# A change to a kernel

A Trainium2 kernel in Tile for eight cores. Each change is traced through the code before it is run; then its result is given, and at the end why.

## The inputs

From the reference program:

~~~python
kernel_name = 'mk_prb_d2_jaxref_r8_40acb0'
~~~

The reference program's inputs, by name, type and shape, before any split over the cores:

~~~text
L0_attn_x: bfloat16 [4, 512, 128]
L0_attn_W_disp: bfloat16 [128, 256]
L0_attn_W_val: bfloat16 [128, 128]
L0_attn_rel_pos_emb: bfloat16 [64, 16]
L0_attn_W_strain: bfloat16 [16, 16]
L0_attn_W_pos: bfloat16 [16, 16]
L0_attn_W_bond: bfloat16 [16, 1]
L0_attn_W_dmg: bfloat16 [16, 16]
L0_attn_b_dmg: bfloat16 [16]
L0_attn_W_dmg_out: bfloat16 [16, 1]
L0_attn_b_dmg_out: bfloat16 [1]
L0_attn_W_cproj: bfloat16 [128, 128]
L0_ffn_scale: bfloat16 [128]
L0_ffn_gate_w: bfloat16 [16, 128]
L0_ffn_gate_b: bfloat16 [16]
L0_ffn_mlp1_w: bfloat16 [16, 256, 128]
L0_ffn_mlp1_b: bfloat16 [16, 256]
L0_ffn_mlp2_w: bfloat16 [16, 128, 128]
L0_ffn_mlp2_b: bfloat16 [16, 128]
L1_attn_w_qkv: bfloat16 [128, 384]
L1_attn_w_out: bfloat16 [128, 128]
L1_ffn_rw1: bfloat16 [128, 512]
L1_ffn_rb1: bfloat16 [512]
L1_ffn_rw2: bfloat16 [512, 8]
L1_ffn_rb2: bfloat16 [8]
L1_ffn_W1: bfloat16 [8, 128, 512]
L1_ffn_b1: bfloat16 [8, 512]
L1_ffn_W2: bfloat16 [8, 512, 128]
L1_ffn_b2: bfloat16 [8, 128]
~~~

## The kernel

This version passes the check below. Parts that the changes do not touch are left out, as marked.

~~~python
from concourse import mybir
import concourse.bass as bass
from concourse.libnrt import PhysicalAddress, get_dma_mask_from_physical, logical_to_physical_core_id
AF = mybir.ActivationFunctionType
ALU = mybir.AluOpType
AX = mybir.AxisListType
ET = mybir.EngineType
BF = mybir.dt.bfloat16
F32 = mybir.dt.float32
I32 = mybir.dt.int32
PSUM = bass.MemoryType.PSUM
T = 512
W = 64
NH = 8
NEG = -1.0e30
# ... lines 16 to 22 stand in the diff
    return {
        "L0_attn_x": (batch, None, None),
        "L0_attn_W_disp": (None, "hbm"),
        "L0_attn_W_val": (None, "hbm"),
        "L0_attn_W_cproj": ("hbm", None),
        "L0_ffn_mlp1_w": ("hbm", None, None),
        "L0_ffn_mlp1_b": ("hbm", None),
        "L0_ffn_mlp2_w": ("hbm", None, None),
        "L0_ffn_mlp2_b": ("hbm", None),
    }
def kernel(tc, ins, outs):
    nc = tc.nc
    with (
# ... lines 36 to 46 stand in the diff
    base = arm.logical - arm.logical % 8
    return PhysicalAddress.from_phys(logical_to_physical_core_id(base + rank, arm.node_id_4), node_id=arm.node_id_4)
def _send(cc, dst, src, sem, arm, rank):
    pa = _peer(arm, rank)
    mask = get_dma_mask_from_physical(arm.pa.phys, pa.phys)
    cc.remote_dma(dst, src, remote_sem=sem, pid=pa.pnc, routing_id=pa.rid, dma_engine_mask=mask)
    return bin(mask).count("1")
def _body(tc, nc, I, out, sb, ps, recv, gath, cc):
    half_v = nc.vector.partition_id() % 2
    half_s = nc.sync.partition_id() % 2
    valD = nc.dram_tensor("valD", [(W - 1) + T, VE], BF)
    rD = nc.dram_tensor("rD", [8, T], BF)
    x1D = nc.dram_tensor("x1D", [T, 128], F32)
    def t_(shape, dt, name, **kw):
        return sb.tile(shape, dt, name=name, **kw)
    def pm(dt=F32, n=512):
        return ps.tile([128, n], dt, name="pm", tag="pm", bufs=2)
    q0, q1 = nc.sync, nc.scalar
    x_sb = t_([128, 4, 128], BF, "x_sb")
    q0.dma_start(out=x_sb[:], in_=I("L0_attn_x")[0].rearrange("(k p) c -> p k c", p=128))
# ... lines 67 to 69 left out
    q1.dma_start(out=wstr[:], in_=I("L0_attn_W_strain")[:, :].unsqueeze(0).to_broadcast([8, 16, 16]))
    wdmg = t_([128, 16], BF, "wdmg")
    q1.dma_start(out=wdmg[:], in_=I("L0_attn_W_dmg")[:, :].unsqueeze(0).to_broadcast([8, 16, 16]))
    vecs = t_([128, 3], BF, "vecs")
    q0.dma_start(out=vecs[:, 0:1], in_=I("L0_attn_W_bond")[:, :].unsqueeze(0).to_broadcast([8, 16, 1]))
    q0.dma_start(out=vecs[:, 1:2], in_=I("L0_attn_W_dmg_out")[:, :].unsqueeze(0).to_broadcast([8, 16, 1]))
    q0.dma_start(out=vecs[:, 2:3], in_=I("L0_attn_b_dmg")[:].unsqueeze(0).unsqueeze(2).to_broadcast([8, 16, 1]))
    wpos = t_([16, 8, 16], BF, "wpos")
    q0.dma_start(out=wpos[:], in_=I("L0_attn_W_pos")[:, :].unsqueeze(1).to_broadcast([16, 8, 16]))
    rel = t_([64, 16], BF, "rel")
    q0.dma_start(out=rel[:], in_=I("L0_attn_rel_pos_emb")[:, :])
    wval = t_([128, 64], BF, "wval")
    q0.dma_start(out=wval[:], in_=I("L0_attn_W_val")[:, :])
    bdo = t_([128, 1], BF, "bdo")
    q0.dma_start(out=bdo[:], in_=I("L0_attn_b_dmg_out")[:].unsqueeze(0).to_broadcast([128, 1]))
    gw = t_([16, 128], BF, "gw")
    q0.dma_start(out=gw[:], in_=I("L0_ffn_gate_w")[:, :])
    gb = t_([128, 16], BF, "gb")
    q0.dma_start(out=gb[:], in_=I("L0_ffn_gate_b")[:].unsqueeze(0).to_broadcast([128, 16]))
    fsc = t_([128, 1], BF, "fsc")
    q0.dma_start(out=fsc[:], in_=I("L0_ffn_scale")[:].unsqueeze(1))
    m1 = t_([128, 1024], BF, "m1")[:].rearrange("p (a b) -> p a b", a=8)
    q0.dma_start(out=m1, in_=I("L0_ffn_mlp1_w")[:, :, :].rearrange("e (i two) c -> i e two c", two=2)[:, :, 0, :])
    b1r = t_([8, 256], BF, "b1r")
    q0.dma_start(out=b1r[:], in_=I("L0_ffn_mlp1_b")[:, :])
    m2 = t_([128, 1024], BF, "m2")[:].rearrange("p (a b) -> p a b", a=8)
    q0.dma_start(out=m2, in_=I("L0_ffn_mlp2_w")[:, :, :].rearrange("e o i -> o e i"))
    b2r = t_([8, 128], BF, "b2r")
    q0.dma_start(out=b2r[:], in_=I("L0_ffn_mlp2_b")[:, :])
    wcp = t_([64, 128], BF, "wcp")
    q0.dma_start(out=wcp[:], in_=I("L0_attn_W_cproj")[:, :])
    wqkv = t_([128, 384], BF, "wqkv")
    q0.dma_start(out=wqkv[:], in_=I("L1_attn_w_qkv")[:, :])
    wout = t_([128, 128], BF, "wout")
    q0.dma_start(out=wout[:], in_=I("L1_attn_w_out")[:, :])
    rw1 = t_([128, 512], BF, "rw1")
    q0.dma_start(out=rw1[:], in_=I("L1_ffn_rw1")[:, :])
    rw2 = t_([128, 4, 8], BF, "rw2")
    q0.dma_start(out=rw2[:], in_=I("L1_ffn_rw2")[:, :].rearrange("(k p) e -> p k e", p=128))
    bias1 = t_([36, 128], BF, "bias1")
    q0.dma_start(out=bias1[0:32, :], in_=I("L1_ffn_b1")[:, :].rearrange("e (k f) -> (e k) f", f=128))
    q0.dma_start(out=bias1[32:36, :], in_=I("L1_ffn_rb1")[:].rearrange("(k f) -> k f", f=128))
    rb2 = t_([1, 8], BF, "rb2")
    q0.dma_start(out=rb2[:], in_=I("L1_ffn_rb2")[:].unsqueeze(0))
    fb2 = t_([8, 128], BF, "fb2")
    q0.dma_start(out=fb2[:], in_=I("L1_ffn_b2")[:, :])
    ident = t_([128, 128], BF, "ident")
    mask8 = t_([128, 8], BF, "mask8")
    nhalf = t_([128, 4], F32, "nhalf")
# ... lines 119 to 203 left out
    q0.dma_start(out=valD[0:63, :], in_=zer[0:63, :])
# ... lines 205 to 210 left out
        return bass.AP(tensor=a.tensor, offset=a.offset + t + 1 + d, ap=[list(a.ap[0]), [1, n_d], [1, n_t]])
    def s_diff(t0, nt, d0, nd, pool):
# ... lines 213 to 215 left out
        g_ = t_([128, 2048], BF, "G", bufs=3)
        G = g_[:].rearrange("p (d t) -> p d t", d=nd)
# ... lines 218 to 256 left out
    def s_bond(t0, nt, d0, nd, pre):
        lo = max(0, 64 - nd - d0) if t0 == 0 else 0
        if t0 == 384:
            G = pre
        else:
            g_ = t_([128, 2048], BF, "G", bufs=3)
            G = g_[:].rearrange("p (d t) -> p d t", d=nd)
        if lo:
            nc.vector.memset(G[:, :, 0:lo], 0.0)
        nc.scalar.activation(G[:, :, lo:], pre[:, :, lo:], AF.Gelu)
        return G
    def stream(t0, nt, ds, nd, lb, ld, radd=False):
# ... lines 269 to 274 left out
    Dl = {}
    def seg_banks():
        return (ps.tile([128, 512], F32, name="lb", tag="lb"), ps.tile([128, 512], F32, name="ld", tag="ld"))
    def softhead(g, lb, ld, half=None, d0=0, d1=W):
# ... lines 279 to 285 left out
        else:
            o = Dl[g][:].rearrange("p (c x) -> p c x", c=2)[:, :, half * 256:(half + 1) * 256]
            nc.vector.scalar_tensor_tensor(o, tz[:].rearrange("p (c x) -> p c x", c=2), -5.0,
                                           lb[:].rearrange("p (c x) -> p c x", c=2), ALU.mult, ALU.add)
    mpart = {}
    def softmax_part(d0, d1):
        m = t_([128, 8], F32, f"mp{d0}")
        nc.vector.tensor_reduce(m[:], Dl[2][:, d0 * 8:d1 * 8].rearrange("p (d h) -> p h d", h=8), AX.X, ALU.max)
        mpart[d0] = m
    def soft_early():
        L = Dl[2][:, 128:512]
        nc.vector.tensor_tensor(L.rearrange("p (d h) -> p d h", h=8), L.rearrange("p (d h) -> p d h", h=8),
                                mpart[16][:].unsqueeze(1).to_broadcast([128, 48, 8]), ALU.subtract)
    def soft_early_w():
        w_ = t_([128, 1024], BF, "Wt", bufs=2)
        nc.scalar.activation(w_[:, 128:512], Dl[2][:, 128:512], AF.Exp)
        return w_
    def soft_late(w_):
# ... lines 304 to 306 left out
        nc.vector.tensor_tensor(L[:, 0:16, :], Dl[2][:, 0:128].rearrange("p (d h) -> p d h", h=8),
                                m[:, 0, :].unsqueeze(1).to_broadcast([128, 16, 8]), ALU.subtract)
        nc.vector.tensor_tensor(L[:, 16, :], mpart[16][:], m[:, 0, :], ALU.subtract)
        nc.scalar.activation(w_[:, 512:648], L[:].rearrange("p a b -> p (a b)"), AF.Exp)
    def soft_w(g, exp=True):
        ks = ((0, 1), (2,))[g]
        n = len(ks)
        L = Dl[g][:, 0:512 * n].rearrange("p (c d h) -> p c d h", c=n, h=8)
        if g == 0:
            nc.vector.tensor_tensor(L[0:64, 0], L[0:64, 0], cm[:].unsqueeze(2).to_broadcast([64, W, 8]), ALU.add)
        m = t_([128, 2, 8], F32, "m", bufs=2)
        for c in range(n):
            nc.vector.tensor_reduce(m[:, c, :], L[:, c].rearrange("p d h -> p h d"), AX.X, ALU.max)
            nc.vector.tensor_tensor(L[:, c], L[:, c], m[:, c, :].unsqueeze(1).to_broadcast([128, W, 8]), ALU.subtract)
        w_ = t_([128, 1024], BF, "Wt", bufs=2)
        if not exp:
            return w_
# ... lines 324 to 335 stand in the diff
        PR = PR or t_([128, 32, VE], BF, "PR", bufs=2)
        for u in us_ or range(nq):
            n = 32 // nq
            us = slice(u * n, u * n + n)
            ds = slice(q * 32 + u * n, q * 32 + u * n + n)
            (eng or nc.vector).tensor_tensor(PR[:, us].rearrange("p d (e h) -> p d e h", e=9),
                                    vw[k][:, ds].rearrange("p d (e h) -> p d e h", e=9),
                                    w3[:, ds].unsqueeze(2).to_broadcast([128, n, 9, 8]), ALU.mult)
        return PR
    def soft_av(pav, PR, q, d0=0, d1=32):
        for d in range(d0, d1):
            nc.tensor.matmul(pav[:, 0:VE], ident[:], PR[:, d, :], start=(q == 0 and d == 0), stop=(q == 1 and d == 31))
    def soft_at(pav):
        ri = t_([128, 8], F32, "ri", bufs=2)
        nc.vector.reciprocal(ri[:], pav[:, 64:72])
        at = t_([128, 64], BF, "at0", bufs=2)
        nc.vector.tensor_tensor(at[:].rearrange("p (h e) -> p e h", h=8),
                                pav[:, 0:64].rearrange("p (e h) -> p e h", e=8),
                                ri[:].unsqueeze(1).to_broadcast([128, 8, 8]), ALU.mult)
        pat = pm(BF, 128)
        nc.tensor.transpose(pat[0:64, 0:128], at[:], ident[:])
        return pat
    def soft_atTc(pat):
        atT = t_([64, 128], BF, "atT", bufs=2)
        nc.vector.tensor_copy(atT[:], pat[0:64, 0:128])
        return atT
    def soft_atT(pat):
        return soft_pc(soft_atTc(pat))
    def soft_pc(atT):
        pc = pm()
        nc.tensor.matmul(pc[:, 0:128], atT[:], wcp[:], start=True, stop=True)
        return pc
    def soft_part(pc, k):
        nc.vector.tensor_tensor(part[:, k, :], pc[:, 0:128], ffo[:, k, :], ALU.add)
        nc.gpsimd.tensor_tensor(xx[:, k, :], xx[:, k, :], part[:, k, :], ALU.add)
    def soft_sum(w3, k):
        pav = pm()
        for q in range(2):
            PR = None
            for u in range(2):
                PR = soft_pr(w3, k, q, 2, PR, (u,))
                soft_av(pav, PR, q, u * 16, u * 16 + 16)
        return pav
    part = t_([128, 4, 128], BF, "part")
    ffo = t_([128, 4, 128], F32, "ffo")
    xx = t_([128, 4, 128], F32, "xx")
    def pair_half(hf):
        lb, ld = seg_banks()
# ... lines 384 to 388 left out
    def chunk_stream(k, ds, banks):
        lb, ld = banks
# ... lines 391 to 399 left out
    q0.dma_start(out=valD[63:, :].rearrange("(k p) f -> p k f", p=128), in_=vsb[:])
    vw = []
    def load_vw(k):
        v = t_([128, W, VE], BF, "vw", bufs=2)
        src = bass.AP(tensor=valD[:, :].tensor, offset=k * 128 * VE, ap=[[VE, 128], [1, W * VE]])
        q0.dma_start(out=v[:].rearrange("p a b -> p (a b)"), in_=src)
# ... lines 406 to 439 left out
    ge = t_([128, 4, 16], F32, "ge")
# ... lines 441 to 459 left out
    q0.dma_start(out=rD[:, :], in_=rT[:])
    m1T = t_([128, 8, 128], BF, "m1T")
    m2T = t_([128, 8, 128], BF, "m2T")
    for src, dst, sc_ in ((m1, m1T, 1.0), (m2, m2T, 4.0)):
# ... lines 464 to 475 left out
        q0.dma_start(out=rbc[:], in_=rD[q * 4:q * 4 + 4, :].unsqueeze(0).to_broadcast([128, 4, T]))
# ... lines 477 to 502 left out
    def l1_consts():
# ... lines 504 to 507 left out
        nc.gpsimd.affine_select(out=mask16[:], in_=mask16[:], pattern=[[8, 16]], compare_op=ALU.is_ge,
                                fill=0.0, base=7, channel_multiplier=-1)
    mask16 = t_([128, 16], BF, "mask16")
    xo = t_([128, 256], BF, "xo")
# ... lines 512 to 518 left out
    def moe_consts():
        pb = pm(BF, 128)
        nc.tensor.transpose(pb[:, 0:36], bias1[:], ident[0:36, 0:36])
        nc.vector.tensor_scalar(nbT[:], pb[:, 0:36], -1.0, None, ALU.mult)
# ... lines 523 to 525 left out
        for e in range(8):
            if e not in SA:
                nc.gpsimd.tensor_copy(bsel[:, e, :, e], bT[:, e * 4:e * 4 + 4])
    def moe_consts2():
        nc.vector.memset(one1[:], 1.0)
        pcr = pm()
        for f in range(4):
            nc.tensor.matmul(pcr[0:1, 0:8], bT[:, 32 + f:33 + f], rw2[:, f, :], start=(f == 0), stop=(f == 3))
        nc.vector.tensor_tensor(cR[:], pcr[0:1, 0:8], rb2[:], ALU.add)
    def moe_bias():
        pce = pm()
        for e in range(8):
            for f in range(4):
                nc.tensor.matmul(pce[:, 0:8], w2[e // 4][:, e % 4, f, :], bsel[:, e, f, :], start=(e == 0 and f == 0), stop=(e == 7 and f == 3))
        cET = t_([128, 8], BF, "cET")
        nc.vector.tensor_copy(cET[:], pce[:, 0:8])
        return cET
    def moe_bias2(cET):
        pct = pm(BF, 128)
# ... lines 545 to 646 stand in the diff
    gates = [t_([128, 8], F32, f"gate{j}") for j in range(2)]
    qm = {}
    def xs(tl):
        return xo[:, tl * 128:(tl + 1) * 128]
    def route_up_mm(tl):
        ph = pm()
        for f in range(4):
            nc.tensor.matmul(ph[:, f * 128:(f + 1) * 128], rw1[:, f * 128:(f + 1) * 128], xs(tl), start=True, stop=True)
        return ph
    def route_ev(ph):
        hr = t_([128, 4, 128], BF, "he", bufs=4)
        nc.vector.tensor_tensor(hr[:], ph[:].rearrange("p (a b) -> p a b", a=4),
                                nbT[:, 32:36].unsqueeze(2).to_broadcast([128, 4, 128]), ALU.max)
        return hr
    def route_up(tl):
        return route_ev(route_up_mm(tl))
    def route_score(hr):
        psc = pm()
        nc.tensor.matmul(psc[:, 0:8], one1[:], cR[:], start=True, stop=False)
        for f in range(4):
            nc.tensor.matmul(psc[:, 0:8], hr[:, f, :], rw2[:, f, :], start=False, stop=(f == 3))
        sc = t_([128, 8], F32, "sc", bufs=2)
        mx_ = t_([128, 8], F32, "mx1", bufs=2)
        zc = t_([128, 8], F32, "zc", bufs=2)
        nc.vector.tensor_copy(sc[:], psc[:, 0:8])
        nc.vector.max(mx_[:], sc[:])
        nc.vector.tensor_scalar(zc[:], sc[:], mx_[:, 0:1], None, ALU.subtract)
        return sc, mx_, zc
    def route_exp(zc, tanh):
        ge_ = t_([128, 8], F32, "ge1", bufs=2)
        if tanh:
            nc.scalar.activation(ge_[:], zc[:], AF.Tanh, scale=-0.5)
            nc.vector.tensor_scalar(ge_[:], ge_[:], 1.0, None, ALU.add)
            nc.vector.reciprocal(ge_[:], ge_[:])
            nc.vector.tensor_scalar(ge_[:], ge_[:], 2.0, -1.0, ALU.mult, ALU.add)
        else:
            nc.scalar.activation(ge_[:], zc[:], AF.Exp)
        return ge_
    def route_gate(tl, sc, mx_, ge_):
        gk = t_([128, 8], F32, "gk", bufs=2)
        nc.vector.scalar_tensor_tensor(gk[:], sc[:], mx_[:, 1:2], ge_[:], ALU.is_ge, ALU.mult)
        gs_ = t_([128, 1], F32, "gs1", bufs=2)
        nc.vector.reduce_sum(gs_[:], gk[:], AX.X)
        nc.vector.reciprocal(gs_[:], gs_[:])
        nc.vector.tensor_scalar(gates[tl][:], gk[:], gs_[:], None, ALU.mult)
    def route_gb(tl):
        gbf = t_([128, 8], BF, "gbf", bufs=2)
        nc.vector.tensor_copy(gbf[:], gates[tl][:])
        return gbf
    def route_gT(gbf):
        pgT = pm(BF, 128)
        nc.tensor.transpose(pgT[0:8, 0:128], gbf[:], ident[:])
        return pgT
    def route_gc(tl, pgT):
        nc.vector.tensor_copy(gT[:, tl * 128:(tl + 1) * 128], pgT[0:8, 0:128])
    def moe_up_mm(tl, e):
        ph = pm()
        for f in range(4):
            nc.tensor.matmul(ph[:, f * 128:(f + 1) * 128], w1[e // 4][:, e % 4, f * 128:(f + 1) * 128], xs(tl), start=True, stop=True)
        return ph
    def moe_ev(e, ph):
        he = t_([128, 4, 128], BF, "he", bufs=4)
        if e in SA:
            for f in range(4):
                nc.scalar.activation(he[:, f, :], ph[:, f * 128:(f + 1) * 128], AF.Relu, bias=pbT[:, e * 4 + f:e * 4 + f + 1])
            return he
        nc.vector.tensor_tensor(he[:], ph[:].rearrange("p (a b) -> p a b", a=4),
                                nbT[:, e * 4:e * 4 + 4].unsqueeze(2).to_broadcast([128, 4, 128]), ALU.max)
        return he
    def moe_down(e, he, tail=True):
        py = ps.tile([128, 512], F32, name="py", tag="ld") if tail else pm()
        for f in range(4):
            nc.tensor.matmul(py[:, 0:128], he[:, f, :], w2[e // 4][:, e % 4, f, :], start=(f == 0), stop=(f == 3))
        return py
    def moe_gate(tl, e, py):
        nc.vector.scalar_tensor_tensor(res[:, tl, :], py[:, 0:128], gates[tl][:, e:e + 1],
# ... lines 723 to 730 stand in the diff
    flag = t_([1, 1], I32, "flag")
    def bound():
        bm = t_([128, 128], BF, "bm")
        nc.gpsimd.memset(bm[:], 1.0)
        nc.gpsimd.affine_select(out=bm[:].rearrange("p (a b) -> p a b", b=8), in_=bm[:].rearrange("p (a b) -> p a b", b=8),
                                pattern=[[-8, 16], [0, 8]], compare_op=ALU.is_ge, fill=0.0, base=0, channel_multiplier=1)
        nc.gpsimd.affine_select(out=bm[:].rearrange("p (a b) -> p a b", b=8), in_=bm[:].rearrange("p (a b) -> p a b", b=8),
                                pattern=[[8, 16], [0, 8]], compare_op=ALU.is_ge, fill=0.0, base=7, channel_multiplier=-1)
        pg_ = pm()
        nc.tensor.matmul(pg_[:, 0:128], wqkv[:, 0:128], wqkv[:, 0:128], start=True, stop=True)
        nc.tensor.matmul(pg_[:, 128:256], wqkv[:, 128:256], wqkv[:, 128:256], start=True, stop=True)
        gq_ = t_([128, 128], F32, "tn")
        nc.vector.tensor_tensor(gq_[:], pg_[:, 0:128], bm[:], ALU.mult)
        nc.vector.tensor_tensor(gq_[:], pg_[:, 128:256], gq_[:], ALU.mult)
# ... lines 745 to 749 left out
    def bound2(rsum, bm32):
        pF = pm()
# ... lines 752 to 756 left out
        nc.vector.tensor_scalar(fl[:], fl[:], -1.0, 1.0, ALU.mult, ALU.add)
# ... lines 758 to 760 left out
    def s_tile():
        return ps.tile([128, 1024], F32, name="S", tag="D", bufs=2)
    def scores(kb, g, sub=None):
        n = N[g]
        nh = 1024 // n
        for h0_ in range(0, 16, nh):
            S = s_tile()
            for j in range(2):
                hs = slice(h0_ + j * nh // 2, h0_ + (j + 1) * nh // 2)
                o = S[:, j * 512:(j + 1) * 512]
                nc.tensor.matmul(o, kT[:, kb * 128:(kb + 1) * 128], qm[g][:, hs, :], start=True, stop=(sub is None))
                if sub is not None:
                    nc.tensor.matmul(o, sub[0], sub[1][:, hs, XS[g]], start=False, stop=True)
            nc.scalar.activation(PT_[0][:, h0_:h0_ + nh, kb, XS[g]], S[:].rearrange("p (h q) -> p h q", h=nh), AF.Exp, scale=SC)
    def zero_bank(t, n):
        nc.tensor.matmul(t[:, 0:n], zrow[:, 0:128], zrow[:, 0:n], start=True, stop=False, skip_group_check=True)
    def weighted(pO, tl, kbs):
        for kb in kbs:
            for h in range(16):
                nc.tensor.matmul(pO[:, tl * 256 + h * 9:tl * 256 + h * 9 + 9], PT_[0][:, h, kb, tl * 128:(tl + 1) * 128], va[:, kb, h, :],
                                 start=False, stop=False, skip_group_check=True)
    at = t_([128, 2, 128], BF, "at1")
    def normalise(tl, p):
        o = p[:, tl * 256:tl * 256 + 144].rearrange("p (h d) -> p h d", h=16)
        ri = t_([128, 16], F32, "ri1", bufs=2)
        nc.vector.reciprocal(ri[:], o[:, :, 8])
# ... lines 787 to 795 stand in the diff
                for j in range(2):
                    nc.tensor.matmul(S[0:n, j * 512:(j + 1) * 512], qm[g][:, hp * 2 + j, :], kT[:], start=True, stop=True)
                nc.vector.tensor_reduce(mq[0:n, i, hp * 2:hp * 2 + 2], S[0:n].rearrange("p (j k) -> p j k", j=2), AX.X, ALU.max)
            p_ = pm(BF, 128)
            nc.tensor.transpose(p_[0:16, 0:n], mq[0:n, i, :], ident[0:n, 0:n])
            nc.vector.tensor_copy(mT[:, XS[g]], p_[0:16, 0:n])
        nc.vector.tensor_tensor(mexp, mT[:].unsqueeze(1).to_broadcast([16, 16, 256]),
                                nident[0:16, 0:16].unsqueeze(2).to_broadcast([16, 16, 256]), ALU.mult)
# ... lines 804 to 810 stand in the diff
        pf = pm()
        p_ = pm(BF, 128)
        nc.tensor.transpose(p_[:, 0:128], at[:, tl, :], ident[:])
        aT = t_([128, 128], BF, "aT", bufs=2)
        nc.vector.tensor_copy(aT[:], p_[:, 0:128])
        nc.tensor.matmul(pf[:, 0:128], gT[:, tl * 128:(tl + 1) * 128], cE[:], start=True, stop=False)
        nc.tensor.matmul(pf[:, 0:128], aT[:], wout[:], start=False, stop=True)
        nc.vector.tensor_tensor(own[:, tl, :], pf[:, 0:128], res[:, tl, :], ALU.add)
# ... lines 819 to 830 stand in the diff
            if tl == 0:
                dst = out[:, hf * 128:(hf + 1) * 128, :].rearrange("b p c -> p b c")
            else:
                dst = out[:, 256:512, :].rearrange("b (p two) c -> two p b c", two=2)[hf]
            eng.dma_start(out=dst, in_=gath[tl][:, hf])
    def units(kb, g):
        nh = 1024 // N[g]
        return [(kb, g, h0_) for h0_ in range(0, 16, nh)]
    def score_mm(u):
        kb, g, h0_ = u
        nh = 1024 // N[g]
        S = s_tile()
        for j in range(2):
            nc.tensor.matmul(S[:, j * 512:(j + 1) * 512], kT[:, kb * 128:(kb + 1) * 128],
                             qm[g][:, h0_ + j * nh // 2:h0_ + (j + 1) * nh // 2, :], start=True, stop=True)
        return S
    def score_exp(u, S):
        kb, g, h0_ = u
        nh = 1024 // N[g]
        nc.scalar.activation(PT_[0][:, h0_:h0_ + nh, kb, XS[g]], S[:].rearrange("p (h q) -> p h q", h=nh), AF.Exp, scale=SC)
    SQ = []
    def score_fill(us, n=2):
        while us and len(SQ) < n:
            u = us.pop(0)
            SQ.append((u, score_mm(u)))
    def score_go(us):
        score_fill(us)
        if SQ:
            score_exp(*SQ.pop(0))
    PH, HE, PY = {}, {}, {}
    def um(j):
        PH[j] = moe_up_mm(j // 8, j % 8)
    def ev(j):
        HE[j] = moe_ev(j % 8, PH.pop(j))
    def dm(j, tail=True):
        PY[j] = moe_down(j % 8, HE.pop(j), tail)
    def gt(j):
        moe_gate(j // 8, j % 8, PY.pop(j))
# ... lines 869 to 887 left out
    va = t_([128, 4, 16, 9], BF, "va")
    kT = t_([128, T], BF, "m1")
    qm["A"] = t_([128, 16, 128], BF, "hs")
    w1, w2 = [], []
    def load_w1(q):
        w1.append(t_([128, 4, 512], BF, "hrs", bufs=2))
        q0.dma_start(out=w1[q][:], in_=I("L1_ffn_W1")[q * 4:q * 4 + 4, :, :].rearrange("e c f -> c e f"))
    def load_w2(q):
        w2.append(t_([128, 4, 4, 128], BF, "th", bufs=2))
        q0.dma_start(out=w2[q][:], in_=I("L1_ffn_W2")[q * 4:q * 4 + 4, :, :].rearrange("e (k f) o -> f e k o", f=128))
    load_w1(0)
    load_w2(0)
    for k, w3 in enumerate(w30):
        soft_part(soft_atT(soft_at(soft_sum(w3, k))), k)
# ... lines 902 to 914 left out
    def lg3(G, dmg, d0):
        s_logits(G, wd if dmg else wb, ld3 if dmg else lb3, d0, 16, 128)
# ... lines 917 to 919 left out
    def av2(PR, q, u):
        soft_av(pav, PR, q, u * 16, u * 16 + 16)
    with tc.manual_schedule(engines=ALL):
# ... lines 923 to 925 left out
        pre32 = s_pre(384, 128, 32, 16)
        G32, fs = diff3(32, True)
        softhead(1, *b2)
        exchange(0)
        lg3(G48, True, 48)
        B48 = s_bond(384, 128, 48, 16, pre48)
# ... lines 932 to 938 stand in the diff
        lg3(B48, False, 48)
        pre16 = s_pre(384, 128, 16, 16, None, (nc.vector, nc.gpsimd))
        w2_ = soft_w1b(w2_)
        w3 = w2_[:, 0:512].rearrange("p (d h) -> p d h", h=8)
        B32 = s_bond(384, 128, 32, 16, pre32)
        lg3(G32, True, 32)
        G0, fs0 = diff3(0, True)
# ... lines 946 to 1136 stand in the diff
    gather(1)
    store(1)
~~~

## The check

Each version is built for the chip and then run in the instruction-level simulator with its race detector on. The run must end, and the outputs must be finite and agree with the reference within bounds. A version can fail by a data race, a semaphore race, a deadlock, NaN or inf, wrong values, a read of memory that it has not written, or a refusal by the build. The simulator fills memory that was never written with NaN and refuses most reads of bytes that still belong to an earlier tile. Tile gives a tile its slot at its first write; tiles of one tag take their slots in the order in which the code first writes them, while other ready work may be reordered; a deadlock over slots is found when the kernel is built.

## Change 1, to the kernel above

~~~diff
--- before.py
+++ after.py
@@ -16,7 +16,7 @@
 EPS = 1e-5
 DB = 16
 VE = 72
-SA = (3, 5, 7)
+SA = (4, 6)
 SAFE_F2 = 32.0
 def input_shard_spec():
     batch = ("core_a", "core_b")
@@ -36,11 +36,11 @@
         tc.tile_pool(name="sb", bufs=1) as sb,
         tc.tile_pool(name="ps", bufs=1, space=PSUM) as ps,
     ):
-        recv = [sb.tile([128, 2, 128] if g == 0 else [128, 1, 128], BF, name=f"recv{g}") for g in range(3)]
+        recv = [sb.tile([128, 2, 128], BF, name=f"recv{g}") for g in range(2)]
         gath = [sb.tile([128, 2, 4, 128], BF, name=f"gath{j}") for j in range(2)]
         for g in gath:
             nc.vector.memset(g[:].rearrange("p a b c -> p (a b c)").bitcast(F32), 0.0)
-        with tc.collective(replica_groups=[list(range(8))], sems=5,
+        with tc.collective(replica_groups=[list(range(8))], sems=4,
                            shared_outs=[r[:] for r in recv + gath]) as cc:
             _body(tc, nc, lambda n: ins[n], outs[0], sb, ps, recv, gath, cc)
 def _peer(arm, rank):
@@ -324,12 +324,12 @@
         nc.scalar.activation(w_[:, 0:512 * n], Dl[g][:, 0:512 * n], AF.Exp)
         return [w_[:, c * 512:(c + 1) * 512].rearrange("p (d h) -> p d h", h=8) for c in range(n)]
     def soft_w1b(w_):
-        z = Dl[1][:, 0:512]
+        z = Dl[1][:, 0:256]
         nc.scalar.activation(z, z, AF.Tanh, scale=-0.5)
         nc.vector.tensor_scalar(z, z, 1.0, None, ALU.add)
         return w_
-    def soft_wh(w_, q):
-        z, o = Dl[1][:, q * 256:q * 256 + 256], w_[:, q * 256:q * 256 + 256]
+    def soft_wh(w_):
+        z, o = Dl[1][:, 0:256], w_[:, 0:256]
         nc.vector.reciprocal(z, z)
         nc.vector.tensor_scalar(o, z, 2.0, -1.0, ALU.mult, ALU.add)
     def soft_pr(w3, k, q, nq, PR=None, us_=None, eng=None):
@@ -545,102 +545,61 @@
         nc.tensor.transpose(pct[0:8, 0:128], cET[:], ident[:])
         nc.vector.tensor_tensor(cE[:], pct[0:8, 0:128], fb2[:], ALU.add)
     xT = {}
-    def l1_x1(k):
-        x1 = t_([128, 128], F32, "x1", bufs=2)
-        nc.vector.tensor_tensor(x1[:], xx[:, k, :], recv[k // 2 + k // 3][:, k if k < 2 else 0, :], ALU.add)
-        s_ = t_([128, 6], F32, "st1", bufs=2)
-        m_ = t_([128, 2], F32, "mv1", bufs=2)
-        nc.vector.bn_stats(s_[:], x1[:])
-        nc.vector.bn_aggr(m_[:], s_[:])
-        e_ = t_([128, 1], F32, "ep1", bufs=2)
-        nc.vector.tensor_scalar(e_[:], m_[:, 1:2], EPS, None, ALU.add)
-        r_ = t_([128, 1], F32, "rs1", bufs=2)
-        nc.gpsimd.tensor_tensor(r_[:], e_[:], nhalf[:, 0:1], ALU.pow)
-        q0.dma_start(out=x1D[k * 128:(k + 1) * 128, :], in_=x1[:])
-        if k == 1:
-            q0.dma_start(out=x1o[:, 0, :], in_=x1D[bass.ds(half_s * 128, 128), :])
-        elif k > 1:
-            q0.dma_start(out=x1o[(k - 2) * 64:(k - 1) * 64, 1, :],
-                         in_=x1D[k * 128:(k + 1) * 128, :].rearrange("(p two) c -> two p c", two=2)[bass.ds(half_s, 1)])
-        return x1, m_, r_
-    def l1_xn(k, x1, m_, r_):
-        x_ = t_([128, 128], BF, "xn1", bufs=2)
-        nc.vector.tensor_scalar(x_[:], x1[:], m_[:, 0:1], r_[:], ALU.subtract, ALU.mult)
-        pT = pm(BF, 128)
-        nc.tensor.transpose(pT[:, 0:128], x_[:], ident[:])
-        return pT
-    def l1_xT(k, pT):
-        if k == 0:
-            xT[0] = t_([128, 2, 128], BF, "xT1", bufs=2)
-        xt = xT[0][:, k, :] if k < 2 else t_([128, 2, 128], BF, "xT1", bufs=2)[:, 0, :]
-        nc.vector.tensor_copy(xt, pT[:, 0:128])
-        return xt
-    def l1_k(k, xt):
-        pk = pm()
-        nc.tensor.matmul(pk[:, 0:128], wqkv[:, 128:256], xt, start=True, stop=True)
-        nc.tensor.matmul(pk[:, 128:256], xt, wqkv[:, 256:384], start=True, stop=True)
-        return pk
-    def l1_kc(k, pk):
-        nc.vector.tensor_copy(kT[:, k * 128:(k + 1) * 128], pk[:, 0:128])
-    def l1_vc(k, pk):
-        nc.vector.tensor_copy(va[:, k, :, 0:8], pk[:, 128:256].rearrange("p (h d) -> p h d", h=16))
-    def l1_o(k, xt):
-        n = 128 if k == 1 else 64
-        o = 0 if k == 1 else k * 64
-        own_x = (xT[0][:, bass.ds(half_v, 1), :] if k == 1 else
-                 xt.rearrange("p (t two) -> p two t", two=2)[:, bass.ds(half_v, 1), :]).rearrange("p a c -> p (a c)")
-        nc.vector.tensor_copy(xo[:, o:o + n], own_x)
-    def l1_qm(k):
-        n = 128 if k == 1 else 64
-        o = 0 if k == 1 else k * 64
-        pq = pm()
-        nc.tensor.matmul(pq[:, 0:n], wqkv[:, 0:128], xo[:, o:o + n], start=True, stop=True)
-        qs = t_([128, 128], BF, "qs", bufs=2)
-        nc.vector.tensor_copy(qs[:, 0:n], pq[:, 0:n])
-        nc.gpsimd.tensor_tensor(qm["ABC"[k - 1]][:], qs[:, 0:n].unsqueeze(1).to_broadcast([128, 16, n]),
-                                mask16[:].unsqueeze(2).to_broadcast([128, 16, n]), ALU.mult)
-    def l1_q(k, xt):
-        l1_o(k, xt)
-        l1_qm(k)
-    def l1_in01():
-        x1 = t_([128, 2, 128], F32, "x101")
-        nc.vector.tensor_tensor(x1[:], xx[:, 0:2, :], recv[0][:], ALU.add)
-        s_ = t_([128, 2, 6], F32, "st01")
-        m_ = t_([128, 2, 2], F32, "mv01")
+    def l1_x(g):
+        x1 = t_([128, 2, 128], F32, "x1")
+        nc.vector.tensor_tensor(x1[:], xx[:, 2 * g:2 * g + 2, :], recv[g][:], ALU.add)
+        s_ = t_([128, 2, 6], F32, "st1")
+        m_ = t_([128, 2, 2], F32, "mv1")
         for k in range(2):
             nc.vector.bn_stats(s_[:, k, :], x1[:, k, :])
         for k in range(2):
             nc.vector.bn_aggr(m_[:, k, :], s_[:, k, :])
-        e_ = t_([128, 2], F32, "ep01")
+        e_ = t_([128, 2], F32, "ep1")
         nc.vector.tensor_scalar(e_[:], m_[:, :, 1], EPS, None, ALU.add)
-        r_ = t_([128, 2], F32, "rs01")
+        r_ = t_([128, 2], F32, "rs1")
         nc.gpsimd.tensor_tensor(r_[:], e_[:], nhalf[:, 0:2], ALU.pow)
-        q0.dma_start(out=x1D[0:256, :].rearrange("(k p) c -> p k c", p=128), in_=x1[:])
-        x1dma.append(q0.dma_start(out=x1o[:, 0, :], in_=x1D[bass.ds(half_s * 128, 128), :]))
+        q0.dma_start(out=x1D[g * 256:(g + 1) * 256, :].rearrange("(k p) c -> p k c", p=128), in_=x1[:])
+        if g == 0:
+            x1dma.append(q0.dma_start(out=x1o[:, 0, :], in_=x1D[bass.ds(half_s * 128, 128), :]))
+        else:
+            q0.dma_start(out=x1o[:, 1, :], in_=x1D[256:512, :].rearrange("(p two) c -> two p c", two=2)[bass.ds(half_s, 1)])
         return x1, m_, r_
     x1dma = []
-    def l1_t01a(x1, m_, r_):
-        x_ = t_([128, 2, 128], BF, "xn01")
+    def l1_t(x1, m_, r_):
+        x_ = t_([128, 2, 128], BF, "xn1")
         pT = pm(BF, 256)
         for k in range(2):
             nc.vector.tensor_scalar(x_[:, k, :], x1[:, k, :], m_[:, k, 0:1], r_[:, k:k + 1], ALU.subtract, ALU.mult)
             nc.tensor.transpose(pT[:, k * 128:(k + 1) * 128], x_[:, k, :], ident[:])
         return pT
-    def l1_t01b(pT):
-        xT[0] = t_([128, 2, 128], BF, "xT1", bufs=2)
-        nc.vector.tensor_copy(xT[0][:].rearrange("p a b -> p (a b)"), pT[:, 0:256])
-        l1_o(1, None)
-    def l1_k01():
+    def l1_xT(g, pT):
+        xT[g] = t_([128, 2, 128], BF, "xT1", bufs=2)
+        nc.vector.tensor_copy(xT[g][:].rearrange("p a b -> p (a b)"), pT[:, 0:256])
+        if g == 0:
+            nc.vector.tensor_copy(xo[:, 0:128], xT[0][:, bass.ds(half_v, 1), :].rearrange("p a c -> p (a c)"))
+        else:
+            nc.vector.tensor_copy(xo[:, 128:256], xT[1][:].rearrange("p k (t two) -> p two (k t)", two=2)[:, bass.ds(half_v, 1), :]
+                                  .rearrange("p a c -> p (a c)"))
+    def l1_kv(g):
         pk = pm()
-        nc.tensor.matmul(pk[:, 0:256], wqkv[:, 128:256], xT[0][:].rearrange("p a b -> p (a b)"), start=True, stop=True)
+        nc.tensor.matmul(pk[:, 0:256], wqkv[:, 128:256], xT[g][:].rearrange("p a b -> p (a b)"), start=True, stop=True)
         for k in range(2):
-            nc.tensor.matmul(pk[:, 256 + k * 128:384 + k * 128], xT[0][:, k, :], wqkv[:, 256:384], start=True, stop=True)
+            nc.tensor.matmul(pk[:, 256 + k * 128:384 + k * 128], xT[g][:, k, :], wqkv[:, 256:384], start=True, stop=True)
         return pk
-    def l1_kv01(pk):
-        nc.vector.tensor_copy(kT[:, 0:256], pk[:, 0:256])
-        nc.vector.tensor_copy(va[:, 0:2, :, 0:8], pk[:, 256:512].rearrange("p (k h d) -> p k h d", k=2, h=16))
-    N = {"A": 128, "B": 64, "C": 64}
-    XS = {"A": slice(0, 128), "B": slice(128, 192), "C": slice(192, 256)}
+    def l1_kvc(g, pk):
+        nc.vector.tensor_copy(kT[:, g * 256:(g + 1) * 256], pk[:, 0:256])
+        nc.vector.tensor_copy(va[:, g * 2:g * 2 + 2, :, 0:8], pk[:, 256:512].rearrange("p (k h d) -> p k h d", k=2, h=16))
+    def l1_q(g):
+        pq = pm()
+        nc.tensor.matmul(pq[:, 0:128], wqkv[:, 0:128], xo[:, g * 128:(g + 1) * 128], start=True, stop=True)
+        return pq
+    def l1_qm(g, pq):
+        qs = t_([128, 128], BF, "qs", bufs=2)
+        nc.vector.tensor_copy(qs[:], pq[:, 0:128])
+        nc.vector.tensor_tensor(qm["AB"[g]][:], qs[:].unsqueeze(1).to_broadcast([128, 16, 128]),
+                                mask16[:].unsqueeze(2).to_broadcast([128, 16, 128]), ALU.mult)
+    N = {"A": 128, "B": 128}
+    XS = {"A": slice(0, 128), "B": slice(128, 256)}
     m2_ = t_([128, 4, 128], F32, "m2")
     res, x1o = m2_[:, 0:2, :], m2_[:, 2:4, :]
     gT = t_([8, 256], BF, "gT")
@@ -723,8 +682,7 @@
                                        x1o[:, tl, :] if e == 0 else res[:, tl, :], ALU.mult, ALU.add)
     n_inc = [None]
     def exchange(g):
-        k0 = (0, 2, 3)[g]
-        src = part[:, k0:k0 + (2 if g == 0 else 1), :]
+        src = part[:, 2 * g:2 * g + 2, :]
         for arm in tc.SwitchCoreId([ET.Pool], n=512):
             n_inc[0] = _send(cc, recv[g][:], src, cc.sems[g], arm, (arm.logical % 8) ^ 1)
         cc.wait_inc(cc.sems[g], n_inc[0], acquire=[recv[g][:]])
@@ -787,9 +745,9 @@
         nc.vector.tensor_tensor(at[:, tl, :].rearrange("p (h d) -> p h d", h=16), o[:, :, 0:8],
                                 ri[:].unsqueeze(2).to_broadcast([128, 16, 8]), ALU.mult)
     def with_true_max(mexp):
-        mq = t_([128, 3, 16], BF, "mq")
+        mq = t_([128, 2, 16], BF, "mq")
         mT = t_([16, 256], BF, "mT")
-        for i, g in enumerate("ABC"):
+        for i, g in enumerate("AB"):
             n = N[g]
             for hp in range(8):
                 S = s_tile()
@@ -804,7 +762,7 @@
         one16 = t_([16, 128], BF, "one16")
         nc.vector.memset(one16[:], 1.0)
         for kb in range(4):
-            for g in "ABC":
+            for g in "AB":
                 scores(kb, g, (one16[:], mexp))
     own = t_([128, 2, 128], BF, "own")
     def final(tl):
@@ -819,12 +777,12 @@
     def gather(tl):
         for arm in tc.SwitchCoreId([ET.Pool], n=512):
             r = arm.logical % 8
-            _send(cc, gath[tl][:, r % 2, r // 2, :], own[:, tl, :], cc.sems[3 + tl], arm, 0)
+            _send(cc, gath[tl][:, r % 2, r // 2, :], own[:, tl, :], cc.sems[2 + tl], arm, 0)
             if r == 0:
                 tot = 0
                 for q in range(8):
                     tot += bin(get_dma_mask_from_physical(_peer(arm, q).phys, arm.pa.phys)).count("1")
-                cc.wait_inc(cc.sems[3 + tl], tot, acquire=[gath[tl][:]])
+                cc.wait_inc(cc.sems[2 + tl], tot, acquire=[gath[tl][:]])
     def store(tl):
         for hf in range(2):
             eng = nc.sync if hf == 0 or tl == 0 else nc.scalar
@@ -932,7 +890,7 @@
         run(fs)
         G16, fs = diff3(16, True)
         w2_ = soft_w(1, False)
-        ln01 = l1_in01()
+        ln01 = l1_x(0)
         with tc.issue_after(x1dma[0].ins):
             load_vw(3)
             load_w2(1)
@@ -946,191 +904,161 @@
         lg3(B32, False, 32)
         run(fs)
         B16 = s_bond(384, 128, 16, 16, pre16)
-        soft_wh(w2_, 0)
-        pT = l1_t01a(*ln01)
-        pav = s_tile()
+        soft_wh(w2_)
+        pT = l1_t(*ln01)
+        pav2 = s_tile()
         PRa = soft_pr(w3, 2, 0, 2, None, (0,))
-        l1_t01b(pT)
-        av2(PRa, 0, 0)
+        l1_xT(0, pT)
+        soft_av(pav2, PRa, 0, 0, 16)
         soft_pr(w3, 2, 0, 2, PRa, (1,))
-        pk = l1_k01()
+        pq = l1_q(0)
         lg3(G16, True, 16)
-        av2(PRa, 0, 1)
-        l1_kv01(pk)
+        l1_qm(0, pq)
         pre0 = s_pre(384, 128, 0, 16, None, (nc.vector, nc.gpsimd))
-        l1_qm(1)
-        soft_wh(w2_, 1)
+        pk = l1_kv(0)
+        for d in range(16, 32):
+            nc.tensor.matmul(pav2[:, 0:VE], ident[:], PRa[:, d, :], start=False, stop=(d == 31))
+        l1_kvc(0, pk)
+        avc = t_([128, VE], BF, "avc")
+        nc.vector.tensor_copy(avc[:], pav2[:, 0:VE])
         lg3(B16, False, 16)
         ph = route_up_mm(0)
         run(fs0)
         softhead(2, *b3, d0=16)
-        PRb = soft_pr(w3, 2, 1, 2, None, (0,))
-        hr = route_ev(ph)
-        av2(PRb, 1, 0)
-        soft_pr(w3, 2, 1, 2, PRb, (1,))
-        B0 = s_bond(384, 128, 0, 16, pre0)
-        lg3(G0, True, 0)
         softmax_part(16, W)
         soft_early()
-        we = soft_early_w()
-        av2(PRb, 1, 1)
-        pat = soft_at(pav)
-        atT = soft_atTc(pat)
-        pc = soft_pc(atT)
-        soft_part(pc, 2)
-        exchange(1)
+        hr = route_ev(ph)
+        B0 = s_bond(384, 128, 0, 16, pre0)
+        us = units(0, "A") + units(1, "A")
+        score_fill(us)
+        lg3(G0, True, 0)
+        sc, mx_, zc = route_score(hr)
+        um(0)
+        ev(0)
         AR2 = t_([128, 32768], BF, "AR")
         PT_.append(AR2[:, 0:16384].rearrange("p (h k q) -> p h k q", h=16, k=4))
-        for i, g_ in enumerate("BC"):
-            qm[g_] = AR2[:, 16384 + i * 1024:16384 + (i + 1) * 1024].rearrange("p (h q) -> p h q", h=16)
+        qm["B"] = AR2[:, 16384:18432].rearrange("p (h q) -> p h q", h=16)
         mexp = AR2[0:16, 20480:24576].rearrange("p (h q) -> p h q", h=16)
-        us = units(0, "A") + units(1, "A") + units(2, "A")
-        score_fill(us, 1)
+        we = soft_early_w()
+        nc.scalar.activation(w2_[:, 256:512], Dl[1][:, 256:512], AF.Exp)
         lg3(B0, False, 0)
-        w3 = we[:, 0:512].rearrange("p (d h) -> p d h", h=8)
-        PRb = soft_pr(w3, 3, 1, 2, None, (1,), nc.gpsimd)
-        PRa = soft_pr(w3, 3, 0, 2, None, (1,))
-        sc, mx_, zc = route_score(hr)
+        w33 = we[:, 0:512].rearrange("p (d h) -> p d h", h=8)
+        PRb = soft_pr(w33, 3, 1, 2, None, (1,), nc.gpsimd)
+        PR2 = soft_pr(w3, 2, 1, 2, None, (1,), nc.gpsimd)
+        PRa = AR2[:, 24576:24576 + 32 * VE].rearrange("p (d e) -> p d e", e=VE)
+        soft_pr(w33, 3, 0, 2, PRa, (1,))
         pav = pm()
         for d in range(16, 32):
             nc.tensor.matmul(pav[:, 0:VE], ident[:], PRa[:, d, :], start=(d == 16), stop=False)
         softhead(2, *b3, d1=16)
         softmax_part(0, 16)
         soft_late(we)
+        um(1)
+        ev(1)
         ge_ = route_exp(zc, False)
-        soft_pr(w3, 3, 1, 2, PRb, (0,))
-        score_fill(us)
+        soft_pr(w33, 3, 1, 2, PRb, (0,))
+        soft_pr(w3, 2, 1, 2, PR2, (0,))
+        wl = we[:, 512:640].rearrange("p (d h) -> p d h", h=8)
+        soft_pr(wl, 3, 0, 2, PRa, (0,))
         for d in range(32):
             nc.tensor.matmul(pav[:, 0:VE], ident[:], PRb[:, d, :], start=False, stop=(d == 31))
-        wl = we[:, 512:640].rearrange("p (d h) -> p d h", h=8)
-        PRc = t_([128, 32, VE], BF, "PR", bufs=2)
-        soft_pr(wl, 3, 0, 2, PRc, (0,))
-        ln2 = l1_x1(2)
-        um(0)
-        ev(0)
-        nc.vector.tensor_tensor(PRc[:, 16, :].rearrange("p (e h) -> p e h", e=9), pav[:, 0:VE].rearrange("p (e h) -> p e h", e=9),
+        score_go(us)
+        pav2 = ps.tile([128, 512], F32, name="py", tag="ld")
+        nc.tensor.matmul(pav2[:, 0:VE], ident[:], avc[:], start=True, stop=False)
+        for d in range(16):
+            nc.tensor.matmul(pav2[:, 0:VE], ident[:], PR2[:, d, :], start=False, stop=False)
+        nc.vector.tensor_tensor(PRa[:, 16, :].rearrange("p (e h) -> p e h", e=9), pav[:, 0:VE].rearrange("p (e h) -> p e h", e=9),
                                 we[:, 640:648].unsqueeze(1).to_broadcast([128, 9, 8]), ALU.mult)
-        pav = pm()
+        pav = ps.tile([128, 512], F32, name="pO", tag="lb")
         for d in range(17):
-            nc.tensor.matmul(pav[:, 0:VE], ident[:], PRc[:, d, :], start=(d == 0), stop=(d == 16))
-        score_go(us)
+            nc.tensor.matmul(pav[:, 0:VE], ident[:], PRa[:, d, :], start=(d == 0), stop=(d == 16))
+        for d in range(16, 32):
+            nc.tensor.matmul(pav2[:, 0:VE], ident[:], PR2[:, d, :], start=False, stop=(d == 31))
         pat = soft_at(pav)
+        pat2 = soft_at(pav2)
         atT = soft_atTc(pat)
         pc = soft_pc(atT)
+        atT = soft_atTc(pat2)
+        pc2 = soft_pc(atT)
         soft_part(pc, 3)
-        pT = l1_xn(2, *ln2)
-        score_go(us)
-        xt = l1_xT(2, pT)
-        l1_o(2, xt)
-        pk = l1_k(2, xt)
-        l1_kc(2, pk)
-        l1_vc(2, pk)
-        l1_qm(2)
-        route_gate(0, sc, mx_, ge_)
-        um(1)
-        ev(1)
+        soft_part(pc2, 2)
+        exchange(1)
         score_go(us)
         um(2)
+        route_gate(0, sc, mx_, ge_)
+        ev(2)
         pO = ps.tile([128, 512], F32, name="pO", tag="lb")
         zero_bank(pO, 512)
-        exchange(2)
-        us += units(0, "B") + units(1, "B") + units(2, "B") + units(3, "A") + units(3, "B")
-        us += units(0, "C") + units(1, "C") + units(2, "C") + units(3, "C")
         fr = nc.values_load(flag[0:1, 0:1], min_val=0, max_val=1)
-        score_go(us)
-        dm(0)
-        ln3 = l1_x1(3)
-        score_go(us)
-        pT = l1_xn(3, *ln3)
-        gt(0)
-        score_go(us)
-        dm(1)
-        xt = l1_xT(3, pT)
-        ev(2)
-        pk = l1_k(3, xt)
-        gt(1)
-        score_go(us)
-        l1_kc(3, pk)
-        l1_o(3, xt)
-        um(3)
-        dm(2)
-        l1_vc(3, pk)
-        ev(3)
-        gt(2)
-        score_go(us)
-        ph = route_up_mm(1)
-        hr = route_ev(ph)
-        l1_qm(3)
-        cET = moe_bias()
-        um(4)
-        dm(3)
-        score_go(us)
-        ev(4)
-        gt(3)
-        sc, mx_, zc = route_score(hr)
-        um(5)
-        dm(4)
-        ge_ = route_exp(zc, False)
-        score_go(us)
-        ev(5)
-        gb0 = route_gb(0)
-        gt(4)
-        weighted(pO, 0, (0,))
-        um(6)
-        score_go(us)
-        moe_bias2(cET)
-        dm(5)
-        ev(6)
-        route_gate(1, sc, mx_, ge_)
-        pg0 = route_gT(gb0)
-        gt(5)
-        gb1 = route_gb(1)
-        um(7)
-        score_go(us)
-        dm(6)
-        route_gc(0, pg0)
-        weighted(pO, 0, (1,))
-        ev(7)
-        gt(6)
-        pg1 = route_gT(gb1)
-        um(8)
-        score_go(us)
-        dm(7)
-        route_gc(1, pg1)
-        weighted(pO, 0, (2,))
-        ev(8)
-        gt(7)
-        um(9)
-        j = 8
-        while SQ or us:
+        done = set()
+        st_ = {}
+        def av(tl, kb):
+            done.add((tl, kb))
+            weighted(pO, tl, (kb,))
+        def h_x():
+            st_["ln"] = l1_x(1)
+        def h_t():
+            st_["pT"] = l1_t(*st_["ln"])
+        def h_o():
+            l1_xT(1, st_["pT"])
+            st_["pk"] = l1_kv(1)
+        def h_k():
+            l1_kvc(1, st_["pk"])
+            st_["pq"] = l1_q(1)
+        def h_q():
+            l1_qm(1, st_["pq"])
+            us.extend(units(2, "A") + units(3, "A"))
+            for kb in range(4):
+                us.extend(units(kb, "B"))
+            score_fill(us)
+        def h_r():
+            st_["ph"] = route_up_mm(1)
+            st_["hr"] = route_ev(st_["ph"])
+        def h_s():
+            st_["sc"] = route_score(st_["hr"])
+            st_["ge"] = route_exp(st_["sc"][2], False)
+            st_["cET"] = moe_bias()
+        def h_g():
+            route_gate(1, st_["sc"][0], st_["sc"][1], st_["ge"])
+            moe_bias2(st_["cET"])
+            st_["gb"] = [route_gb(0), route_gb(1)]
+        def h_gT(tl):
+            route_gc(tl, route_gT(st_["gb"][tl]))
+        def h_qr():
+            h_q()
+            h_r()
+        hooks = [None, h_x, h_t, h_o, h_k, h_qr, h_s, h_g, lambda: h_gT(0), lambda: h_gT(1)]
+        j = 0
+        while j < 16 or SQ or us:
             score_go(us)
-            dm(j)
-            ev(j + 1)
-            gt(j)
-            if j + 2 < 16:
-                um(j + 2)
+            if j < 16:
+                dm(j)
+                if j + 3 < 16:
+                    um(j + 3)
+                gt(j)
+                if j + 3 < 16:
+                    ev(j + 3)
+            if j < len(hooks) and hooks[j]:
+                hooks[j]()
+            if 2 <= j < 4:
+                av(0, j - 2)
+            if j == 9:
+                av(0, 2)
+            if j == 11:
+                av(0, 3)
+            if j in (13, 15):
+                av(1, (j - 13) // 2)
             j += 1
     with tc.If(fr > 0):
         zero_bank(pO, 512)
         with_true_max(mexp)
-        weighted(pO, 0, (0, 1, 2))
+        for tl, kb in sorted(done):
+            weighted(pO, tl, (kb,))
     with tc.manual_schedule(engines=ALL):
-        fins = [lambda: weighted(pO, 0, (3,)), lambda: normalise(0, pO), lambda: weighted(pO, 1, (0, 1)), lambda: final(0),
-                lambda: weighted(pO, 1, (2, 3)), lambda: normalise(1, pO)]
-        while j < 16:
-            dm(j)
-            if fins:
-                fins.pop(0)()
-            if j + 1 < 16:
-                ev(j + 1)
-            gt(j)
-            if fins:
-                fins.pop(0)()
-            if j + 2 < 16:
-                um(j + 2)
-            j += 1
-        for f in fins:
-            f()
+        normalise(0, pO)
+        weighted(pO, 1, [kb for kb in range(4) if (1, kb) not in done])
+        final(0)
+        normalise(1, pO)
         final(1)
     gather(0)
     store(0)
~~~

### Trace

1. Hunks in order.
   - `SA` becomes `(4, 6)`: which experts ScalarE evacuates.
   - `recv` becomes two `[128, 2, 128]` tiles, `sems` 5 to 4.
   - `soft_w1b` and `soft_wh` cover `Dl[1][:, 0:256]` only.
   - `l1_*` helpers are merged into pair helpers; groups A, B, C become A, B with 128 queries each.
   - `exchange`, `gather` and `with_true_max` are reindexed.
   - The tail is rewritten: `pav2`, `avc`, `PR2`, `PRa` inside `AR2`, `hooks`, `done`. Tags touched include `PR`, `AR`, `lb`, `ld`, `D`, `pm`, `he`.

2. SA. Non-SA experts evacuate `max(h, -b)` and restore b through `bsel`. SA experts use `Relu` with `pbT[:, e*4+f]`, and `if e not in SA` skips their `bsel` copy. Both use the same tuple. The setup of `pbT` and the clearing of `bsel` are left out.

3. Semaphores. `cc.sems[g]` has g in {0, 1}; `cc.sems[2 + tl]` gives 2 and 3. All four indices are below `sems=4` and each serves one exchange or gather. `exchange(g)` sends `part[:, 2*g:2*g+2, :]` into a `recv[g]` of the same shape. Could `exchange(1)` send early? It follows both `soft_part(pc, 3)` and `soft_part(pc2, 2)`, which write slices 3 and 2. The wait `n_inc[0]` is the mask count of a symmetric pair. Closed.

4. Token order. Row p of `x1o[:, 1, :]` is token 256+2p+half. `xT[1]` through `"p k (t two) -> p two (k t)"` gives column 64k+t = token 256+128k+2t+half, the same order. k has stride 128 and t stride 2 with count 64, so k and t merge into one step. `store(1)` uses `(p two)` on 256:512, which agrees.

5. Exp split. The first half is tanh(-x/2), +1, reciprocal, times 2, minus 1, which is e^x. Columns 256:512 now come from `nc.scalar.activation(w2_[:, 256:512], Dl[1][:, 256:512], AF.Exp)`. Reads with q=0 cover `ds` 0..31, columns 0..255, after `soft_wh(w2_)`. `PR2` with q=1 covers 256..511 and is issued after that Exp. `soft_w(1, False)` already subtracted the maximum. Values hold.
   Question: does `Dl[2]`, first written by `softhead(2, *b3, d0=16)`, share a slot with `Dl[1]`, now read later? If it did, VectorE would wait on a ScalarE Exp queued behind `soft_early_w`, which reads `Dl[2]`: a cycle. The `Dl` allocation is left out, so this stays open.

6. k=2 sum. `pav2 = s_tile()` takes d 0..15 with start at d=0, then 16..31 with start=False; `avc` copies it. The new `pav2` in tag `ld` starts with ident times `avc` and adds 32 terms of `PR2`: d 0..15 from VectorE (u=0), d 16..31 from GpSimd (u=1). Total 64 terms, each once. `avc` is bf16, a rounding like that of `PR` itself. GpSimd operands are all SBUF.

7. k=3 sum. `PRa` lies in `AR2` at 24576..26880, beside PT 0..16384, `qm["B"]` 16384..18432 and `mexp` 20480..24576: disjoint, below 32768. `pav` sums d 16..31 and all of `PRb`, is scaled by `we[:, 640:648]` into `PRa[:, 16, :]`, and 17 terms follow. The overwrite of slice 16 comes after its PE read in code order, and Tile tracks that. `PRa` is an AP reaching `PR or t_(...)`; its truth test is a builder detail not printed.

8. AR slot. The first `AR2` write is now the VectorE `soft_pr(w33, 3, 0, 2, PRa, (1,))`, before `softhead(2, *b3, d1=16)`. Could the old AR tile still be needed? The remaining feature readers are `lg3(G0...)` and `lg3(B0...)`, issued on PE earlier; `lg3(B0)` waits only for work earlier in code order. Printed lines show no later AR reader.

9. PSUM slots: `pm` 2 banks, `lb` 1, `ld` 1, `D` 2x2 = 8.
   - `D`: `pav2` is freed by the `avc` copy; `score_fill(us)` then takes two S tiles, freed by later `score_exp`.
   - `ld`: b3's bank is last read by `softhead(2, d1=16)`, ahead of the new `pav2`; `soft_at(pav2)` frees it before `dm(0)`. Then `dm(j)` and `gt(j)` alternate.
   - `lb`: b3, then `pav`, then `pO` after `soft_at(pav)`.
   - `pm` before the loop, from `psc` on: `psc`, `um(0)`, `pav`, `um(1)` with `ev(1)`, `pat`, `pat2`, `pc` after `pat`'s copy, `pc2` after `pat2`'s, `um(2)` with `ev(2)`. Never three live.
   - `pm` in the loop: pT (j=2) with `um(6)` at j=3, `pk` with `um(7)`, `pq` with `um(8)`: two at most.
   No cycle.

10. `PR` has two slots: the k=2 `PRa` is consumed before `PR2`, so `PRb` and `PR2` fit. `Wt` holds `w2_` and `we`. `he` has four: before the loop hr, e0, e1, e2, with hr released by `route_score`. At j=5: e6, e7, e8 and the second hr. At j=6 `dm(6)` frees e6 before `ev(9)`. Fits.

11. Loop by hand. Before it, two `score_go` calls take kb0. j=0 and j=1 take kb1, so `av(0, 0)` at j=2 and `av(0, 1)` at j=3 read finished PT. `h_x` at j=1, `h_t` 2, `h_o` 3, `h_k` 4. At j=5 `um(8)` reads `xo[:, 128:256]`, written by `h_o`. `h_q` then adds 12 units. kb2 A finishes at j=7, kb3 A at j=9: `av(0, 2)` at j=9 and `av(0, 3)` at j=11 are fine. B: kb0 at j=10, 11; kb1 at 12, 13; `av(1, 0)` at 13 and `av(1, 1)` at 15 follow. kb2 and kb3 end at j=17, where the loop empties. `gates[1]` is set at j=7, before `gt(8)`; `gT` at j=8, 9, before `final`.

12. pO. `zero_bank` starts the bank and `weighted` uses start=False. The Trainium skill's PSUM page says a start matmul clears the bits of the whole bank; no other start reaches pO except `zero_bank` in the If, which then replays every pair in `done`. Remaining pairs (1,2) and (1,3) follow the If, using whichever PT is current. `normalise(0, pO)` reading beside PE writes of columns 256 up is the same bank between engines; Tile serialises it.

13. `l1_qm` moves from GpSimd to VectorE, with `qs` and `mask16` both in SBUF: legal. `qs[:]` is written in the line before. `l1_x(1)` reuses `x1`, `st1` and `mv1`, whose first readers ended in `l1_t`. New space is `avc`, 144 bytes, while the `x101`, `st01` and `xn01` tags are gone.

14. Weighing. Ordering, counts, slots and PT coverage close on the printed lines. The riskiest access is the late ScalarE read of `Dl[1][:, 256:512]`; its data side closes on `soft_w(1, False)` and the Exp line, its slot side rests on an unseen allocation. The early `AR2` write is next. No fault is established, so the forecast is a pass.

Verdict before the run: it passes the check (chance of passing: 73 in 100).

### Result

The version passed the check.

## Why change 1 passed

A near version read memory that it had not written, or went out of bounds:

~~~text
concourse.bass_interp.WorkerFailure: Worker process crashed during simulation: 3 (exit code 1), 4 (exit code 1)
Worker 3 raised RuntimeError: Attempt to read data for sbuf tensor gate1_639 (id: 116) accessed memory that's uninitialized
(The other workers' errors are in this exception's `raised`, and on stderr.)
~~~

From that version to this one:

~~~diff
--- before.py
+++ after.py
@@ -1025,5 +1025,8 @@
         def h_gT(tl):
             route_gc(tl, route_gT(st_["gb"][tl]))
-        hooks = [None, h_x, None, h_t, h_o, h_k, h_q, h_r, h_s, h_g, lambda: h_gT(0), lambda: h_gT(1)]
+        def h_qr():
+            h_q()
+            h_r()
+        hooks = [None, h_x, h_t, h_o, h_k, h_qr, h_s, h_g, lambda: h_gT(0), lambda: h_gT(1)]
         j = 0
         while j < 16 or SQ or us:
~~~

The near version broke at the first read of `gates[1]`. `moe_gate` reads `gates[tl][:, e:e + 1]`, and `gt(j)` calls it with `j // 8`, so `gt(8)` is the first `moe_gate` call that reads the second gate tile (the other printed reader, `route_gb(1)`, stands in `h_g` after the write). Its only printed writer is `route_gate(1, ...)`, called in `h_g`. In each trip `gt(j)` comes before `hooks[j]()`, so `h_g` must sit at index 7 or lower.

In the passing list `h_g` is at index 7: it runs at the end of trip 7, after `h_s` at 6 has made the scores and `h_r`, inside `h_qr` at 5, the hidden layer. `gt(8)` follows in trip 8.

In the near version a `None` stood at index 2 and `h_q` and `h_r` had separate entries, so `h_g` was at index 9. `gt(8)` in trip 8 and `gt(9)` in trip 9 came before that write. The message names exactly this tile: `gate1_639` "accessed memory that's uninitialized". Dropping the `None` and merging two hooks into `h_qr` moved `h_g` two trips earlier.

The deciding rule comes from the code order and the message: for a VectorE read such as the one in `moe_gate`, a tile must be written before its first read.

The trace in hindsight. The forecast was right. Step 11 decided it: "`gates[1]` is set at j=7, before `gt(8)`", the line the near version broke, though step 14 ranked other accesses as riskier. Its unit count recounts: 4 A units run by j=1, 12 more run from j=6 to j=17.

Step 13 is false in "whose first readers ended in `l1_t`": `st1` is read by `bn_aggr` inside `l1_x`, and `x1` also by the DMA with `in_=x1[:]`.

Step 5 (`Dl` slots), step 8 (AR readers), step 2 (`pbT`, `bsel`) and step 7 (truth test of an AP) rested on left-out lines or builder behaviour; the pass settles them for the build and simulator only. A chip run was not run.

To carry over. When a hand-scheduled loop runs its hooks by trip index after that trip's consumers, check for each hooked write that its index is lower than the first trip whose consumers ahead of the hook read the result.
